# A change to a kernel

A Trainium2 kernel in raw Bass. Each change is traced through the code before it is run; then its result is given, and at the end why.

## The inputs

From the reference program:

~~~python
kernel_name = 'mk_conv_preact_d2_conv_nchw768_r2_e7c208'
~~~

The reference program's inputs, by name, type and shape:

~~~text
x: float32 [16, 384, 32, 32]
L0_conv_offset: float32 [48, 2]
~~~

## The kernel

This version passes the check below.

~~~python
import numpy as np
import concourse.bass as bass
from concourse import mybir
from contextlib import ExitStack
FP32 = mybir.dt.float32
FP16 = mybir.dt.float16
INT32 = mybir.dt.int32
ALU = mybir.AluOpType
ACT = mybir.ActivationFunctionType
AX = mybir.AxisListType
BATCH, CHANNELS, HEIGHT, WIDTH = 16, 384, 32, 32
PIXELS = HEIGHT * WIDTH
OFFSETS = 48
BIND = CHANNELS // OFFSETS
PX_SCALE = 64.0
CT = CHANNELS // 128
GROUP = CHANNELS // 32
EPS = 1e-5
TARGET = 512
ROUND = 12582912.0
FAR = 31.5
HALF_SCALE = 256.0
RING = 12
EXTRA = BATCH - RING
DEEP = 3
FAST = 9
TAPS_X, TAPS_Y = WIDTH, 6
MORE_LINKS = 33
CHUNKS = 8
LATE_PATCH = {4: (0, 1), 5: (2,), 6: (3,), 7: (4, 5)}
SUM_PAIRS = [(a, b) for a in range(CT) for b in range(CT) if abs(a - b) <= 1]
CLUSTER = 8
CLUSTERS = OFFSETS // CLUSTER
SP_CLUSTERS, ACT_CLUSTERS = (0, 1, 2), (5, 4, 3)
POOL_LOW = range(3, BATCH, 2)
G_IOTA, G_DX, G_DY, G_NEAR = 0, 48, 83, 92
G_ROW = G_NEAR + 44
G_COL = G_ROW + CHUNKS
G_EYE = G_COL + 1
G_SUM = G_EYE + 128
G_END = G_SUM + 128 * len(SUM_PAIRS)
def geometry_constants():
    g = np.zeros((128, G_END), np.float32)
    p = np.arange(128)
    yi, xi = p // WIDTH, p % WIDTH
    g[:, G_IOTA:G_IOTA + OFFSETS] = np.arange(OFFSETS)
    g[:, G_DX:G_DX + 32] = xi[:, None] - np.arange(32)[None]
    g[:, G_DX + 32:G_DX + 35] = [-1, 0, 1]
    g[:, G_DY:G_DY + 6] = yi[:, None] - np.arange(6)[None] + 1
    g[:, G_DY + 6:G_DY + 9] = [-1, 0, 1]
    g[:, G_NEAR:G_NEAR + 44] = np.abs(g[:, G_DX:G_DX + 44]) <= 1
    g[:, G_ROW:G_ROW + CHUNKS] = 4 * np.arange(CHUNKS)[None] + yi[:, None]
    g[:, G_COL] = xi
    g[:, G_EYE:G_EYE + 128] = np.eye(128)
    for n, (a, b) in enumerate(SUM_PAIRS):
        g[:, G_SUM + 128 * n:G_SUM + 128 * (n + 1)] = (128 * b + p[:, None]) // GROUP == (128 * a + p[None]) // GROUP
    return g
def hadamard_constants():
    h = np.array([[1.0]], np.float32)
    while h.shape[0] < 128:
        h = np.block([[h, h], [h, -h]])
    return np.concatenate([h, -h], axis=1).astype(np.float16)
def place_of(i):
    return (i - EXTRA) % RING
def blocks_in(u):
    return (FAST - u + DEEP - 1) // DEEP
def build(nc, x_pad, offset, geo, had, out):
    ds = bass.ds
    x1_rows = nc.dram_tensor("x1_rows", [CHANNELS, BATCH * PIXELS], FP32).ap()
    stat_rows = nc.dram_tensor("stat_rows", [CHANNELS, BATCH * 2], FP32).ap()
    gn_rows = nc.dram_tensor("gn_rows", [CHANNELS, BATCH * 2], FP32).ap()
    x_bcp = x_pad[:, PIXELS:PIXELS + CHANNELS * PIXELS].rearrange("b (t c n) -> b c t n", t=CT, c=128)
    out_v = out.rearrange("b (t c) h w -> b c t (h w)", t=CT)
    ctx = ExitStack()
    with ctx:
        def sb(name, shape, dt=FP32):
            return ctx.enter_context(nc.sbuf_tensor(name, shape, dt))
        def sem(name):
            return ctx.enter_context(nc.semaphore(name))
        ring = sb("ring", [128, CT, RING, PIXELS])
        blk = sb("blk", [128, 2 * DEEP, PIXELS])
        parts = sb("parts", [128, 2, 2, CT, PIXELS], FP16)
        geo_sb = sb("geo_sb", [128, G_END])
        had_sb = sb("had_sb", [128, 2, 128], FP16)
        off_sb = sb("off_sb", [128, 2 * OFFSETS])
        px = sb("px", [128, 5, OFFSETS])
        wk = sb("wk", [128, 6, OFFSETS])
        rank = sb("rank", [128, OFFSETS])
        scrap = sb("scrap", [128, 4])
        count_f = sb("count_f", [128, 1])
        count_i = sb("count_i", [128, 1], INT32)
        sel = sb("sel", [128, FAST, 5])
        taps = sb("taps", [128, FAST, 44])
        norm = sb("norm", [128, FAST, 2])
        view = sb("view", [128, FAST, CHUNKS + 1])
        place_f = sb("place_f", [128, FAST, 3])
        place = sb("place", [128, FAST, 3], INT32)
        rows = sb("rows", [128, OFFSETS + CLUSTERS], INT32)
        halfstat = sb("halfstat", [128, 4, CT - 1, 2, 6])
        pivot = sb("pivot", [128, BATCH])
        sums = sb("sums", [128, 2, BATCH])
        stat = sb("stat", [128, CT, BATCH, 2])
        gn = sb("gn", [128, CT, BATCH, 2])
        tmp = sb("tmp", [128, 3, CT, BATCH])
        moment = sb("moment", [128, CT, BATCH])
        blk_gn = sb("blk_gn", [128, FAST, 2])
        blk_half = sb("blk_half", [128, DEEP, 2, 6])
        blk_stat = sb("blk_stat", [128, DEEP, 2])
        early = parts[:, :, :, :, :].rearrange("p a b c d -> p (a b c d)").bitcast(FP32)
        wide = early[:, 0:OFFSETS * OFFSETS]
        flip = early[:, 0:2 * PIXELS].rearrange("p (u j c) -> p u j c", u=2, c=128)
        conv_w = early[:, OFFSETS * OFFSETS:OFFSETS * OFFSETS + FAST * TAPS_Y * TAPS_X]\
            .rearrange("p (k y x) -> p k y x", k=FAST, y=TAPS_Y)
        ps = [ctx.enter_context(nc.psum_tensor(f"ps{n}", [128, 2, 512], FP32)) for n in range(4)]
        load_done = [sem(f"load_done{n}") for n in range(4)]
        const_in = sem("const_in")
        dve_link = sem("dve_link")
        stat_done = sem("stat_done")
        sum_stat_done = sem("sum_stat_done")
        rank_done = sem("rank_done")
        place_done = sem("place_done")
        exp_in = sem("exp_in")
        exp_done = sem("exp_done")
        conv_w_done = sem("conv_w_done")
        sum_in = sem("sum_in")
        sum_done = sem("sum_done")
        std_in = sem("std_in")
        std_done = sem("std_done")
        gn_done = sem("gn_done")
        x_in = [sem(f"x_in{u}") for u in range(DEEP)]
        shift_in = [sem(f"shift_in{u}") for u in range(DEEP)]
        gn_in = [sem(f"gn_in{k}") for k in range(FAST)]
        centred = sem("centred")
        flipped = sem("flipped")
        flip_masked = sem("flip_masked")
        convolved = sem("convolved")
        x1_done = sem("x1_done")
        blk_stat_done = sem("blk_stat_done")
        blk_out = [sem(f"blk_out{u}") for u in range(DEEP)]
        xn_done = [sem(f"xn_done{t}") for t in range(CT)]
        mixed = [sem(f"mixed_{name}") for name in ("a", "b")]
        high_done = [sem(f"high_done_{name}") for name in ("a", "b", "w")]
        low_done = [sem(f"low_done_{name}") for name in ("a", "b", "w")]
        product_done = sem("product_done")
        result_done = sem("result_done")
        store_done = [sem(f"store_done{u}") for u in range(2)]
        reload_done = sem("reload_done")
        patch_done = sem("patch_done")
        late_patch_done = sem("late_patch_done")
        stat_patched = sem("stat_patched")
        gn_out = sem("gn_out")
        stat_out = sem("stat_out")
        more_link = sem("more_link")
        more_placed = sem("more_placed")
        more_exp_in = sem("more_exp_in")
        more_exp_done = sem("more_exp_done")
        more_conv_w = sem("more_conv_w")
        more_in = sem("more_in")
        more_centred = sem("more_centred")
        more_flipped = sem("more_flipped")
        more_masked = sem("more_masked")
        more_convolved = sem("more_convolved")
        more_ready = sem("more_ready")
        more_out = sem("more_out")
        more_patched = sem("more_patched")
        block = ctx.enter_context(nc.Block())
        def bc(ap, shape):
            return ap.broadcast_to(shape)
        def first_tile(n):
            return blk[:, n % 2, :]
        def last_tile(n):
            return blk[:, 2 + n % 2, :]
        middle, sum_a = blk[:, 4, :], blk[:, 5, :]
        def mix_a(eng, n):
            eng.wait_ge(xn_done[0], n + 1)
            eng.wait_ge(xn_done[2], n + 1)
            if n >= 1:
                eng.wait_ge(low_done[0], n)
            eng.tensor_tensor(sum_a, first_tile(n), last_tile(n), ALU.add).then_inc(mixed[0], 1)
        def mix_b(eng, n):
            eng.wait_ge(mixed[0], n + 1)
            eng.tensor_tensor(last_tile(n), first_tile(n), last_tile(n), ALU.subtract).then_inc(mixed[1], 1)
        def low(eng, n, s, source):
            eng.wait_ge(high_done[s], n + 1)
            if n >= 2:
                eng.wait_ge(product_done, CT * (n - 1))
            eng.tensor_tensor(parts[:, n % 2, 1, s, :], source, parts[:, n % 2, 0, s, :], ALU.subtract).then_inc(low_done[s], 1)
        def patch(eng, clusters, first, count, signal, ready=None):
            def row_of(n):
                return eng.value_load(rows[0:1, n:n + 1], min_val=0, max_val=CHANNELS - BIND)
            def fetch(f, row):
                tile, part = BIND * f // 128, BIND * f % 128
                eng.dma_start(ring[part:part + BIND, tile, 0:count, :],
                              x1_rows[ds(row, BIND), first * PIXELS:(first + count) * PIXELS]
                              .rearrange("c (b n) -> c b n", n=PIXELS)).then_inc(signal, 16)
            for cluster in clusters:
                members = range(CLUSTER * cluster, CLUSTER * (cluster + 1))
                if ready is None:
                    for f in members:
                        fetch(f, row_of(f))
                else:
                    with eng.If(row_of(OFFSETS + cluster) < FAST * BIND):
                        for f in members:
                            row = row_of(f)
                            with eng.If(row < FAST * BIND):
                                ready()
                                fetch(f, row)
        def fast_blocks_out(eng):
            for u in range(DEEP):
                eng.wait_ge(blk_out[u], 32 * blocks_in(u))
        def patch_kept(eng, clusters, active):
            with eng.If(active > FAST):
                eng.wait_ge(more_out, 32 * (OFFSETS - FAST))
                fast_blocks_out(eng)
                patch(eng, clusters, EXTRA, RING, more_patched)
                eng.wait_ge(more_patched, 16 * OFFSETS)
            patch(eng, clusters, EXTRA, RING, patch_done, lambda: fast_blocks_out(eng))
        @block.sync
        def _(sp):
            sp.dma_start(off_sb[:, :], bc(offset.rearrange("(a f) k -> a (f k)", a=1), [128, 2 * OFFSETS])).then_inc(const_in, 16)
            sp.dma_start(geo_sb[:, :], geo).then_inc(const_in, 16)
            sp.dma_start(had_sb[:, :, :], had.rearrange("p (s n) -> p s n", s=2)).then_inc(const_in, 16)
            for i in range(BATCH):
                if i >= 4:
                    sp.wait_ge(load_done[i % 4], 16 * (i // 4))
                if i >= RING:
                    sp.wait_ge(stat_done, i - RING + 1)
                    sp.wait_ge(sum_stat_done, i - RING + 1)
                sp.dma_start(ring[:, :, place_of(i), :], x_bcp[i]).then_inc(load_done[i % 4], 16)
            def fetch_shifted(k):
                at = sp.value_load(place[0:1, k, 2:3], min_val=1, max_val=PIXELS * (CHANNELS - BIND + 2) - 1)
                if k >= DEEP:
                    sp.wait_ge(flipped, k - DEEP + 1)
                sp.dma_start(blk[:, DEEP + k % DEEP, :],
                             x_pad[:, ds(at, BIND * PIXELS)].rearrange("b (c n) -> b c n", c=BIND)).then_inc(shift_in[k % DEEP], 16)
            def fetch_plain(k):
                at = sp.value_load(place[0:1, k, 1:2], min_val=PIXELS, max_val=PIXELS * (CHANNELS - BIND + 1))
                if k >= DEEP:
                    sp.wait_ge(blk_out[k % DEEP], 32 * (k // DEEP))
                sp.dma_start(blk[:, k % DEEP, :],
                             x_pad[:, ds(at, BIND * PIXELS)].rearrange("b (c n) -> b c n", c=BIND)).then_inc(x_in[k % DEEP], 16)
            def fetch_gn(k):
                at = sp.value_load(place[0:1, k, 0:1], min_val=0, max_val=CHANNELS - BIND)
                sp.dma_start(blk_gn[:, k, :], gn_rows[ds(at, BIND), :].rearrange("c (b k) -> b c k", k=2)).then_inc(gn_in[k], 16)
            sp.wait_ge(place_done, 1)
            for k in range(DEEP):
                fetch_shifted(k)
                fetch_plain(k)
            sp.wait_ge(gn_done, 1)
            sp.dma_start(gn_rows.rearrange("(t c) n -> c t n", t=CT), gn[:, :, :, :].rearrange("c t b k -> c t (b k)")).then_inc(gn_out, 16)
            sp.wait_ge(gn_out, 16)
            for k in range(DEEP):
                fetch_gn(k)
            for k in range(DEEP, FAST + 1):
                if k < FAST:
                    fetch_gn(k)
                    fetch_shifted(k)
                if k > DEEP:
                    fetch_plain(k - 1)
            active = sp.value_load(count_i[0:1, 0:1], min_val=0, max_val=OFFSETS)
            with sp.If(active > FAST):
                for u in range(DEEP):
                    sp.wait_ge(blk_out[u], 32 * blocks_in(u))
                with sp.Fori(FAST, OFFSETS) as k:
                    m = k - FAST
                    sp.wait_ge(more_placed, 1)
                    sp.sem_clear(more_placed)
                    c_at = sp.value_load(place[0:1, 0, 0:1], min_val=0, max_val=CHANNELS - BIND)
                    x_at = sp.value_load(place[0:1, 0, 1:2], min_val=PIXELS, max_val=PIXELS * (CHANNELS - BIND + 1))
                    s_at = sp.value_load(place[0:1, 0, 2:3], min_val=1, max_val=PIXELS * (CHANNELS - BIND + 2) - 1)
                    sp.dma_start(blk[:, 0, :], x_pad[:, ds(x_at, BIND * PIXELS)].rearrange("b (c n) -> b c n", c=BIND)).then_inc(more_in, 16)
                    sp.dma_start(blk[:, DEEP, :], x_pad[:, ds(s_at, BIND * PIXELS)].rearrange("b (c n) -> b c n", c=BIND)).then_inc(more_in, 16)
                    sp.dma_start(blk_gn[:, 0, :], gn_rows[ds(c_at, BIND), :].rearrange("c (b k) -> b c k", k=2)).then_inc(more_in, 16)
                    sp.wait_ge(more_ready, m + 1)
                    sp.dma_start(x1_rows[ds(k * BIND, BIND), :].rearrange("c (b n) -> b c n", b=BATCH), blk[:, 0, :]).then_inc(more_out, 16)
                    sp.dma_start(stat_rows[ds(c_at, BIND), :].rearrange("c (b k) -> b c k", k=2), blk_stat[:, 0, :]).then_inc(more_out, 16)
            def store(i):
                n = i - EXTRA
                sp.wait_ge(result_done, CT * (n + 1))
                if n >= 2:
                    sp.wait_ge(store_done[n % 2], 16 * (n // 2))
                sp.dma_start(out_v[i % BATCH], ring[:, :, place_of(i), :]).then_inc(store_done[n % 2], 16)
            def reload(j):
                sp.wait_ge(store_done[j % 2], 16 * (j // 2 + 1))
                sp.dma_start(ring[:, :, j, :], x_bcp[j]).then_inc(reload_done, 16)
            patch_kept(sp, SP_CLUSTERS, active)
            for n in range(BATCH):
                if n == EXTRA:
                    reload(n - 1)
                store(n + EXTRA)
                if 1 <= n < EXTRA:
                    reload(n - 1)
                if n in LATE_PATCH:
                    if n == min(LATE_PATCH):
                        with sp.If(active > FAST):
                            sp.wait_ge(reload_done, 16 * EXTRA)
                            patch(sp, range(CLUSTERS), 0, EXTRA, more_patched)
                            sp.wait_ge(more_patched, 16 * 2 * OFFSETS)
                    patch(sp, LATE_PATCH[n], 0, EXTRA, late_patch_done, lambda: sp.wait_ge(reload_done, 16 * EXTRA))
            for u in range(2):
                sp.wait_ge(store_done[u], 16 * (BATCH // 2))
        @block.gpsimd
        def _(pool):
            def leave(k, u):
                c_at = pool.value_load(place[0:1, k, 0:1], min_val=0, max_val=CHANNELS - BIND)
                pool.wait_ge(x1_done, k + 1)
                pool.dma_start(x1_rows[BIND * k:BIND * (k + 1), :].rearrange("c (b n) -> b c n", b=BATCH), blk[:, u, :]).then_inc(blk_out[u], 16)
                pool.wait_ge(blk_stat_done, k + 1)
                pool.dma_start(stat_rows[ds(c_at, BIND), :].rearrange("c (b k) -> b c k", k=2), blk_stat[:, u, :]).then_inc(blk_out[u], 16)
            pool.wait_ge(rank_done, 1)
            pool.wait_ge(place_done, 1)
            pool.wait_ge(stat_out, 16)
            for k in range(FAST):
                leave(k, k % DEEP)
            active = pool.value_load(count_i[0:1, 0:1], min_val=0, max_val=OFFSETS)
            fast_blocks_out(pool)
            with pool.If(active > FAST):
                pool.wait_ge(more_out, 32 * (OFFSETS - FAST))
            pool.dma_start(stat[:, :, :, :].rearrange("p t b k -> p t (b k)"),
                          stat_rows.rearrange("(t c) n -> c t n", t=CT)).then_inc(stat_patched, 16)
            for n in range(1, BATCH):
                mix_a(pool, n)
                mix_b(pool, n)
                if n in POOL_LOW:
                    low(pool, n, 2, middle)
        @block.scalar
        def _(act):
            act.wait_ge(exp_in, 1)
            act.activation(taps[:, :, :], taps[:, :, :], ACT.Exp, scale=-2.0).then_inc(exp_done, 1)
            for i in range(BATCH):
                act.wait_ge(load_done[i % 4], 16 * (i // 4 + 1))
                image = ring[:, CT - 1, place_of(i), :]
                if i >= 2:
                    act.wait_ge(sum_stat_done, i - 1)
                unused = [ps[2 * (i % 2) + n][:, :, :].rearrange("p a n -> p (a n)") for n in range(2)]
                act.activation(pivot[:, i:i + 1], image[:, 0:1], ACT.Copy)
                act.activation(unused[0], image, ACT.Identity,
                               bias=image[:, 0:1], scale=-1.0, accum_out=sums[:, 0, i:i + 1])
                act.activation(unused[1], image, ACT.Square,
                               bias=image[:, 0:1], scale=-1.0, accum_out=sums[:, 1, i:i + 1]).then_inc(sum_stat_done, 1)
            act.wait_ge(std_in, 1)
            act.activation(tmp[:, 1, :, :], tmp[:, 1, :, :], ACT.Sqrt).then_inc(std_done, 1)
            def centre(k, u):
                act.wait_ge(shift_in[u], 16 * (k // DEEP + 1))
                act.wait_ge(gn_in[k], 16)
                act.activation(blk[:, DEEP + u, :], blk[:, DEEP + u, :], ACT.Identity,
                               bias=blk_gn[:, k, 0:1], scale=1.0).then_inc(centred, 1)
            act.wait_ge(gn_done, 1)
            act.dma_start(stat_rows.rearrange("(t c) n -> c t n", t=CT), stat[:, :, :, :].rearrange("c t b k -> c t (b k)")).then_inc(stat_out, 16)
            for k in range(FAST):
                centre(k, k % DEEP)
            active = act.value_load(count_i[0:1, 0:1], min_val=0, max_val=OFFSETS)
            with act.If(active > FAST):
                with act.Fori(FAST, OFFSETS) as k:
                    m = k - FAST
                    act.wait_ge(more_exp_in, m + 1)
                    act.activation(taps[:, 0:1, :], taps[:, 0:1, :], ACT.Exp, scale=-2.0).then_inc(more_exp_done, 1)
                    act.wait_ge(more_in, 48 * m + 48)
                    act.activation(blk[:, DEEP, :], blk[:, DEEP, :], ACT.Identity,
                                   bias=blk_gn[:, 0, 0:1], scale=1.0).then_inc(more_centred, 1)
            patch_kept(act, ACT_CLUSTERS, active)
            act.wait_ge(std_in, 2)
            act.activation(tmp[:, 1, :, :], tmp[:, 1, :, :], ACT.Sqrt).then_inc(std_done, 1)
            act.wait_ge(gn_done, 2)
            def normalise(n, t, target):
                i = n + EXTRA
                act.activation(target, ring[:, t, place_of(i), :], ACT.Identity,
                               bias=gn[:, t, i % BATCH, 1:2], scale=gn[:, t, i % BATCH, 0:1]).then_inc(xn_done[t], 1)
            def outer_tiles(n):
                if n == RING:
                    act.wait_ge(late_patch_done, 16 * FAST)
                if n >= 2:
                    act.wait_ge(mixed[1], n - 1)
                normalise(n, 0, first_tile(n))
                if n >= 2:
                    act.wait_ge(low_done[1], n - 1)
                normalise(n, 2, last_tile(n))
            def middle_tile(n):
                if n >= 1:
                    act.wait_ge(low_done[2], n)
                normalise(n, 1, middle)
                if n >= 2:
                    act.wait_ge(product_done, CT * (n - 1))
                act.wait_ge(xn_done[1], n + 1)
                high(n, 2, middle)
            def high_a(n):
                act.wait_ge(mixed[0], n + 1)
                high(n, 0, sum_a)
            def high_b(n):
                act.wait_ge(mixed[1], n + 1)
                high(n, 1, last_tile(n))
            def high(n, s, source):
                act.activation(parts[:, n % 2, 0, s, :], source, ACT.Copy).then_inc(high_done[s], 1)
            act.wait_ge(patch_done, 16 * FAST)
            outer_tiles(0)
            middle_tile(0)
            for n in range(BATCH):
                if n == 0:
                    high_a(n)
                if n + 1 < BATCH:
                    outer_tiles(n + 1)
                if n > 0:
                    high_a(n)
                high_b(n)
                if n + 1 < BATCH:
                    middle_tile(n + 1)
        @block.tensor
        def _(pe):
            pe.wait_ge(const_in, 48)
            def group_sums(turn):
                for step in range(2):
                    pe.wait_ge(sum_in, 2 * turn + step + 1)
                    for n, (a, b) in enumerate(SUM_PAIRS):
                        last = pe.matmul(ps[0][:, step, BATCH * a:BATCH * (a + 1)],
                                         geo_sb[:, G_SUM + 128 * n:G_SUM + 128 * (n + 1)],
                                         stat[:, b, :, 0] if step == 0 else moment[:, b, :],
                                         start=(n == 0), stop=(n == len(SUM_PAIRS) - 1))
                    last.then_inc(sum_done, 1)
            group_sums(0)
            pe.wait_ge(gn_done, 1)
            pe.wait_ge(conv_w_done, 1)
            eye = geo_sb[:, G_EYE:G_EYE + 128]
            def transpose_block(pixels, shifted):
                for j in range(CHUNKS):
                    last = pe.transpose(pixels[:, j // 4, 128 * (j % 4):128 * (j % 4 + 1)],
                                        shifted[:, 128 * j:128 * (j + 1)], eye)
                return last
            def convolve_block(sums, pixels, weights):
                for bank in range(2):
                    seen = 16 * bank
                    for j in range(3 * bank, 3 * bank + 5):
                        lo = max(4 * j - 1, 16 * bank)
                        hi = min(4 * j + 5, 16 * bank + 16)
                        for a, b in ((lo, seen), (seen, hi)):
                            if a < b:
                                last = pe.matmul(sums[:, bank, 32 * (a - 16 * bank):32 * (b - 16 * bank)],
                                                 pixels[:, j, :], weights[:, a - (4 * j - 1):b - (4 * j - 1), :],
                                                 start=(j == 3 * bank), stop=(j == 3 * bank + 4 and b == hi))
                        seen = hi
                return last
            def transposes(k):
                pe.wait_ge(centred, k + 1)
                if k >= 2:
                    pe.wait_ge(flip_masked, k - 1)
                transpose_block(ps[k % 2], blk[:, DEEP + k % DEEP, :]).then_inc(flipped, 1)
            def convolve(k):
                pe.wait_ge(flip_masked, k + 1)
                if k >= 2:
                    pe.wait_ge(x1_done, k - 1)
                convolve_block(ps[2 + k % 2], flip[:, k % 2], conv_w[:, k]).then_inc(convolved, 1)
            transposes(0)
            for k in range(FAST):
                if k + 1 < FAST:
                    transposes(k + 1)
                convolve(k)
            pe.wait_ge(rank_done, 1)
            active = pe.value_load(count_i[0:1, 0:1], min_val=0, max_val=OFFSETS)
            with pe.If(active > FAST):
                pe.wait_ge(x1_done, FAST)
                with pe.Fori(FAST, OFFSETS) as k:
                    m = k - FAST
                    pe.wait_ge(more_centred, m + 1)
                    transpose_block(ps[0], blk[:, DEEP, :]).then_inc(more_flipped, 1)
                    pe.wait_ge(more_masked, m + 1)
                    pe.wait_ge(more_conv_w, m + 1)
                    convolve_block(ps[2], flip[:, 1], conv_w[:, 0]).then_inc(more_convolved, 1)
            group_sums(1)
            operands = (((0, 0), (2, 0)), ((0, 0), (2, 1)), ((2, 0), (1, 0)))
            for n in range(BATCH):
                for m in range(CT):
                    if CT * n + m >= 4:
                        pe.wait_ge(result_done, CT * n + m - 3)
                    sums = ps[(CT * n + m) % 4]
                    for at, (s, sign) in enumerate(operands[m]):
                        pe.wait_ge(low_done[s], n + 1)
                        for h in range(2):
                            for part in range(2):
                                last = pe.matmul(sums[:, h, :], had_sb[:, sign, :],
                                                 parts[:, n % 2, part, s, 512 * h:512 * (h + 1)],
                                                 start=(at == 0 and part == 0), stop=(at == 1 and part == 1))
                    last.then_inc(product_done, 1)
        @block.vector
        def _(dve):
            links = [0]
            def link(ins):
                links[0] += 1
                ins.then_inc(dve_link, 1)
                dve.wait_ge(dve_link, links[0])
            dve.wait_ge(const_in, 48)
            iota = geo_sb[:, G_IOTA:G_IOTA + OFFSETS]
            off_v = off_sb[:, :].rearrange("p (f k) -> p k f", k=2)
            o, rnd = wk[:, 0:2, :], px[:, 1:3, :]
            link(dve.tensor_scalar(o, off_v, PX_SCALE, 64.0, ALU.mult, ALU.min))
            link(dve.tensor_scalar(o, o, -64.0, None, ALU.max))
            link(dve.tensor_scalar(wk[:, 2:4, :], o, ROUND, None, ALU.add))
            link(dve.tensor_scalar(rnd, wk[:, 2:4, :], ROUND, None, ALU.subtract))
            link(dve.tensor_tensor(px[:, 3:5, :], o, rnd, ALU.subtract))
            dve.tensor_copy(px[:, 0, :], iota)
            link(dve.tensor_tensor(wk[:, 4:6, :], rnd, rnd, ALU.mult))
            link(dve.tensor_scalar(wk[:, 4:6, :], wk[:, 4:6, :], FAR * FAR, None, ALU.is_lt))
            link(dve.tensor_tensor(wk[:, 0, :], wk[:, 4, :], wk[:, 5, :], ALU.mult))
            link(dve.tensor_reduce(count_f[:, :], wk[:, 0, :], AX.X, ALU.add))
            dve.tensor_copy(count_i[:, :], count_f[:, :])
            link(dve.scalar_tensor_tensor(wk[:, 1, :], wk[:, 0, :], -float(OFFSETS), iota, ALU.mult, ALU.add))
            wide_v = wide.rearrange("p (f g) -> p f g", f=OFFSETS)
            full = [128, OFFSETS, OFFSETS]
            link(dve.tensor_tensor(wide_v, bc(wk[:, 1:2, :], full),
                                   bc(wk[:, 1, :].rearrange("p (f o) -> p f o", o=1), full), ALU.is_lt))
            link(dve.tensor_reduce(rank[:, :], wide_v, AX.X, ALU.add))
            link(dve.tensor_scalar(wk[:, 0, :], rank[:, :], float(BIND), None, ALU.mult))
            link(dve.tensor_reduce(wk[:, 1, 0:CLUSTERS], wk[:, 0, :].rearrange("p (a b) -> p a b", b=CLUSTER), AX.X, ALU.min))
            dve.tensor_copy(rows[:, 0:OFFSETS], wk[:, 0, :])
            dve.tensor_copy(rows[:, OFFSETS:], wk[:, 1, 0:CLUSTERS]).then_inc(rank_done, 1)
            def slot_parameters(slot_ids, n, link, placed, exp_in, exp_done, exp_count, weighed):
                keep = slice(0, n)
                shape = [128, n, OFFSETS]
                hit = wide[:, 0:n * OFFSETS].rearrange("p (k f) -> p k f", k=n)
                pick = wide[:, n * OFFSETS:2 * n * OFFSETS].rearrange("p (k f) -> p k f", k=n)
                rank_v = rank[:, :].rearrange("p (o f) -> p o f", o=1)
                link(dve.tensor_tensor(hit, bc(rank_v, shape), bc(slot_ids, shape), ALU.is_equal))
                for v in range(5):
                    link(dve.tensor_tensor(pick, hit, bc(px[:, v:v + 1, :], shape), ALU.mult))
                    link(dve.tensor_reduce(sel[:, keep, v], pick, AX.X, ALU.add))
                f, dx, dy = sel[:, keep, 0:1], sel[:, keep, 1:2], sel[:, keep, 2:3]
                link(dve.tensor_scalar(place_f[:, keep, 0:1], f, float(BIND), None, ALU.mult))
                link(dve.tensor_scalar(place_f[:, keep, 1:2], f, float(BIND * PIXELS), float(PIXELS), ALU.mult, ALU.add))
                link(dve.scalar_tensor_tensor(place_f[:, keep, 2:3], dy, -float(WIDTH), dx, ALU.mult, ALU.subtract))
                link(dve.tensor_scalar(place_f[:, keep, 2:3], place_f[:, keep, 2:3], 1.0 - PIXELS, PIXELS - 1.0, ALU.max, ALU.min))
                link(dve.tensor_tensor(place_f[:, keep, 2:3], place_f[:, keep, 2:3], place_f[:, keep, 1:2], ALU.add))
                dve.tensor_copy(place[:, keep, :], place_f[:, keep, :]).then_inc(placed, 1)
                link(dve.tensor_tensor(taps[:, keep, 0:35], bc(geo_sb[:, G_DX:G_DX + 35].rearrange("p (o d) -> p o d", o=1), [128, n, 35]),
                                       bc(sel[:, keep, 3:4], [128, n, 35]), ALU.add))
                link(dve.tensor_tensor(taps[:, keep, 35:44], bc(geo_sb[:, G_DY:G_DY + 9].rearrange("p (o d) -> p o d", o=1), [128, n, 9]),
                                       bc(sel[:, keep, 4:5], [128, n, 9]), ALU.add))
                dve.tensor_tensor(taps[:, keep, :], taps[:, keep, :], taps[:, keep, :], ALU.mult).then_inc(exp_in, 1)
                link(dve.tensor_tensor(view[:, keep, 0:CHUNKS], bc(geo_sb[:, G_ROW:G_ROW + CHUNKS].rearrange("p (o d) -> p o d", o=1), [128, n, CHUNKS]),
                                       bc(dy, [128, n, CHUNKS]), ALU.subtract))
                link(dve.tensor_tensor(view[:, keep, CHUNKS:], bc(geo_sb[:, G_COL:G_COL + 1].rearrange("p (o d) -> p o d", o=1), [128, n, 1]),
                                       dx, ALU.subtract))
                link(dve.tensor_scalar(view[:, keep, :], view[:, keep, :], 15.5, None, ALU.subtract))
                link(dve.tensor_tensor(view[:, keep, :], view[:, keep, :], view[:, keep, :], ALU.mult))
                link(dve.tensor_scalar(view[:, keep, :], view[:, keep, :], 256.0, None, ALU.is_lt))
                link(dve.tensor_tensor(view[:, keep, 0:CHUNKS], view[:, keep, 0:CHUNKS], bc(view[:, keep, CHUNKS:], [128, n, CHUNKS]), ALU.mult))
                dve.wait_ge(exp_done, exp_count)
                link(dve.tensor_tensor(taps[:, keep, :], taps[:, keep, :],
                                       bc(geo_sb[:, G_NEAR:G_NEAR + 44].rearrange("p (o d) -> p o d", o=1), [128, n, 44]), ALU.mult))
                link(dve.tensor_reduce(norm[:, keep, 0:1], taps[:, keep, 32:35], AX.X, ALU.add))
                link(dve.tensor_reduce(norm[:, keep, 1:2], taps[:, keep, 41:44], AX.X, ALU.add))
                link(dve.reciprocal(norm[:, keep, :], norm[:, keep, :]))
                link(dve.tensor_tensor(taps[:, keep, 0:32], taps[:, keep, 0:32], bc(norm[:, keep, 0:1], [128, n, 32]), ALU.mult))
                link(dve.tensor_tensor(taps[:, keep, 35:41], taps[:, keep, 35:41], bc(norm[:, keep, 1:2], [128, n, 6]), ALU.mult))
                link(dve.tensor_tensor(conv_w[:, keep, :, :],
                                       bc(taps[:, keep, 35:41].rearrange("p k (y o) -> p k y o", o=1), [128, n, 6, 32]),
                                       bc(taps[:, keep, 0:32].rearrange("p k (o x) -> p k o x", o=1), [128, n, 6, 32]), ALU.mult))
                dve.tensor_copy(norm[:, keep, :], norm[:, keep, :]).then_inc(weighed, 1)
            def slot_ids(k, n):
                return geo_sb[:, ds(G_IOTA + k, n)].rearrange("p (k o) -> p k o", o=1)
            slot_parameters(slot_ids(0, FAST), FAST, link, place_done, exp_in, exp_done, 1, conv_w_done)
            def combine(i):
                dve.wait_ge(stat_done, i + 1)
                for t in range(CT - 1):
                    last = dve.bn_aggr(stat[:, t, i, :], halfstat[:, i % 4, t, :, :].rearrange("p h s -> p (h s)"))
                return last
            for i in range(BATCH):
                dve.wait_ge(load_done[i % 4], 16 * (i // 4 + 1))
                for t in range(CT - 1):
                    for h in range(2):
                        last = dve.bn_stats(halfstat[:, i % 4, t, h, :], ring[:, t, place_of(i), 512 * h:512 * (h + 1)])
                last.then_inc(stat_done, 1)
                if i >= 1:
                    combine(i - 1)
            link(combine(BATCH - 1))
            dve.wait_ge(sum_stat_done, BATCH)
            deviation, second_moment = tmp[:, 1, 0, :], tmp[:, 2, 0, :]
            link(dve.tensor_scalar(deviation, sums[:, 0, :], 1.0 / PIXELS, None, ALU.mult))
            dve.tensor_tensor(stat[:, CT - 1, :, 0], pivot[:, :], deviation, ALU.subtract)
            link(dve.tensor_tensor(second_moment, deviation, deviation, ALU.mult))
            link(dve.scalar_tensor_tensor(stat[:, CT - 1, :, 1], sums[:, 1, :], 1.0 / PIXELS, second_moment, ALU.mult, ALU.subtract))
            def groupnorm(turn, second):
                mean = stat[:, :, :, 0]
                var = stat[:, :, :, 1]
                dve.memset(scrap[:, 0:1], 0.0).then_inc(sum_in, 1)
                dve.wait_ge(sum_done, 2 * turn + 1)
                group_mean, variance, rstd = (tmp[:, n, :, :] for n in range(3))
                def summed(step):
                    return ps[0][:, step, 0:CT * BATCH].rearrange("p (t b) -> p t b", t=CT)
                link(dve.tensor_scalar(group_mean, summed(0), 1.0 / GROUP, None, ALU.mult))
                link(dve.tensor_tensor(moment[:, :, :], mean, group_mean, ALU.subtract))
                link(dve.tensor_tensor(moment[:, :, :], moment[:, :, :], moment[:, :, :], ALU.mult))
                dve.tensor_tensor(moment[:, :, :], moment[:, :, :], var, ALU.add).then_inc(sum_in, 1)
                dve.wait_ge(sum_done, 2 * turn + 2)
                dve.tensor_scalar(variance, summed(1), 1.0 / GROUP, EPS, ALU.mult, ALU.add).then_inc(std_in, 1)
                dve.wait_ge(std_done, turn + 1)
                link(dve.reciprocal(rstd, variance))
                first, other = gn[:, :, :, 0], gn[:, :, :, 1]
                if not second:
                    dve.tensor_scalar(first, group_mean, -1.0, None, ALU.mult)
                    link(dve.tensor_copy(other, rstd))
                else:
                    link(dve.tensor_scalar(first, rstd, HALF_SCALE, None, ALU.mult))
                    link(dve.scalar_tensor_tensor(other, group_mean, -1.0, first, ALU.mult, ALU.mult))
                dve.memset(scrap[:, 1:2], 0.0).then_inc(gn_done, 1)
            groupnorm(0, False)
            def mask_pixels(pixels, shifted, k):
                return dve.tensor_tensor(pixels, shifted[:, :, :].rearrange("p a (j c) -> p (a j) c", c=128),
                                         bc(view[:, k, 0:CHUNKS].rearrange("p (j o) -> p j o", o=1), [128, CHUNKS, 128]), ALU.mult)
            def add_displaced(x1, sums, rstd):
                return dve.scalar_tensor_tensor(x1, sums[:, :, :].rearrange("p a n -> p (a n)"), rstd, x1, ALU.mult, ALU.add)
            def mask_block(k):
                dve.wait_ge(flipped, k + 1)
                if k >= 2:
                    dve.wait_ge(convolved, k - 1)
                mask_pixels(flip[:, k % 2], ps[k % 2], k).then_inc(flip_masked, 1)
            def add_block(k):
                u = k % DEEP
                dve.wait_ge(convolved, k + 1)
                dve.wait_ge(x_in[u], 16 * (k // DEEP + 1))
                add_displaced(blk[:, u, :], ps[2 + k % 2], blk_gn[:, k, 1:2]).then_inc(x1_done, 1)
                dve.wait_ge(x1_done, k + 1)
                for h in range(2):
                    last = dve.bn_stats(blk_half[:, u, h, :], blk[:, u, 512 * h:512 * (h + 1)])
                link(last)
                dve.bn_aggr(blk_stat[:, u, :], blk_half[:, u, :, :].rearrange("p h s -> p (h s)")).then_inc(blk_stat_done, 1)
            mask_block(0)
            for k in range(FAST):
                if k + 1 < FAST:
                    mask_block(k + 1)
                add_block(k)
            active = dve.value_load(count_i[0:1, 0:1], min_val=0, max_val=OFFSETS)
            with dve.If(active > FAST):
                dve.wait_ge(convolved, FAST)
                for u in range(DEEP):
                    dve.wait_ge(blk_out[u], 32 * blocks_in(u))
                with dve.Fori(FAST, OFFSETS) as k:
                    m = k - FAST
                    step = [0]
                    def more(ins):
                        step[0] += 1
                        ins.then_inc(more_link, 1)
                        dve.wait_ge(more_link, MORE_LINKS * m + step[0])
                    slot_parameters(slot_ids(k, 1), 1, more, more_placed, more_exp_in, more_exp_done, m + 1, more_conv_w)
                    dve.wait_ge(more_flipped, m + 1)
                    mask_pixels(flip[:, 1], ps[0], 0).then_inc(more_masked, 1)
                    dve.wait_ge(more_convolved, m + 1)
                    more(add_displaced(blk[:, 0, :], ps[2], blk_gn[:, 0, 1:2]))
                    for h in range(2):
                        last = dve.bn_stats(blk_half[:, 0, h, :], blk[:, 0, 512 * h:512 * (h + 1)])
                    more(last)
                    dve.memset(scrap[:, 2:3], 0.0)
                    dve.bn_aggr(blk_stat[:, 0, :], blk_half[:, 0, :, :].rearrange("p h s -> p (h s)")).then_inc(more_ready, 1)
                    dve.wait_ge(more_out, 32 * m + 32)
                    dve.memset(scrap[:, 3:4], 0.0)
                    assert step[0] == MORE_LINKS, step[0]
            dve.wait_ge(stat_patched, 16)
            groupnorm(1, True)
            def result(n, m):
                i = n + EXTRA
                dve.wait_ge(product_done, CT * n + m + 1)
                dve.scalar_tensor_tensor(ring[:, m, place_of(i), :], ps[(CT * n + m) % 4][:, :, :].rearrange("p a n -> p (a n)"),
                                         1.0 / (HALF_SCALE * float(np.sqrt(TARGET))), ring[:, m, place_of(i), :],
                                         ALU.mult, ALU.add).then_inc(result_done, 1)
            mix_a(dve, 0)
            mix_b(dve, 0)
            low(dve, 0, 2, middle)
            for n in range(BATCH):
                low(dve, n, 0, sum_a)
                if n >= 1:
                    result(n - 1, 1)
                low(dve, n, 1, last_tile(n))
                if n >= 1:
                    result(n - 1, 2)
                if n + 1 < BATCH and n + 1 not in POOL_LOW:
                    low(dve, n + 1, 2, middle)
                result(n, 0)
            for m in range(1, CT):
                result(BATCH - 1, m)
def kernel(x, L0_conv_offset):
    import concourse.bacc as bacc
    from concourse.bass_utils import run_bass_kernel_spmd
    x = np.ascontiguousarray(x)
    x_pad = np.zeros((BATCH, (CHANNELS + 2) * PIXELS), x.dtype)
    x_pad[:, PIXELS:PIXELS * (CHANNELS + 1)] = x.reshape(BATCH, -1)
    arrays = {"x_pad": x_pad, "offset": np.ascontiguousarray(L0_conv_offset),
              "geo": geometry_constants(), "had": hadamard_constants()}
    nc = bacc.Bacc("TRN2", target_bir_lowering=False, num_devices=1)
    args = [nc.dram_tensor(name, a.shape, mybir.dt.from_np(a.dtype), kind="ExternalInput").ap() for name, a in arrays.items()]
    out = nc.dram_tensor("out", (BATCH, CHANNELS, HEIGHT, WIDTH), FP32, kind="ExternalOutput").ap()
    build(nc, *args, out)
    r = run_bass_kernel_spmd(nc, [arrays], core_ids=[0])
    return r.results[0]["out"]
~~~

## The check

Each version is built for the chip and then run in the instruction-level simulator with its race detector on. The run must end, and the outputs must be finite and agree with the reference within bounds. A version can fail by a data race, a semaphore race, a deadlock, NaN or inf, wrong values, a read of memory that it has not written, or a refusal by the build. The simulator fills memory that was never written with NaN and refuses most reads of bytes that still belong to an earlier tile.

## Change 1, to the kernel above

~~~diff
--- before.py
+++ after.py
@@ -79,21 +79,18 @@
             return ctx.enter_context(nc.semaphore(name))
         ring = sb("ring", [128, CT, RING, PIXELS])
         blk = sb("blk", [128, 2 * DEEP, PIXELS])
+        other_a = sb("other_a", [128, PIXELS])
         parts = sb("parts", [128, 2, 2, CT, PIXELS], FP16)
         geo_sb = sb("geo_sb", [128, G_END])
         had_sb = sb("had_sb", [128, 2, 128], FP16)
         off_sb = sb("off_sb", [128, 2 * OFFSETS])
-        px = sb("px", [128, 5, OFFSETS])
-        wk = sb("wk", [128, 6, OFFSETS])
         rank = sb("rank", [128, OFFSETS])
         scrap = sb("scrap", [128, 4])
         count_f = sb("count_f", [128, 1])
         count_i = sb("count_i", [128, 1], INT32)
         sel = sb("sel", [128, FAST, 5])
-        taps = sb("taps", [128, FAST, 44])
         norm = sb("norm", [128, FAST, 2])
         view = sb("view", [128, FAST, CHUNKS + 1])
-        place_f = sb("place_f", [128, FAST, 3])
         place = sb("place", [128, FAST, 3], INT32)
         rows = sb("rows", [128, OFFSETS + CLUSTERS], INT32)
         halfstat = sb("halfstat", [128, 4, CT - 1, 2, 6])
@@ -111,6 +108,14 @@
         flip = early[:, 0:2 * PIXELS].rearrange("p (u j c) -> p u j c", u=2, c=128)
         conv_w = early[:, OFFSETS * OFFSETS:OFFSETS * OFFSETS + FAST * TAPS_Y * TAPS_X]\
             .rearrange("p (k y x) -> p k y x", k=FAST, y=TAPS_Y)
+        spare = OFFSETS * OFFSETS + FAST * TAPS_Y * TAPS_X
+        px = early[:, spare:spare + 5 * OFFSETS].rearrange("p (v f) -> p v f", v=5)
+        spare += 5 * OFFSETS
+        wk = early[:, spare:spare + 6 * OFFSETS].rearrange("p (v f) -> p v f", v=6)
+        spare += 6 * OFFSETS
+        taps = early[:, spare:spare + FAST * 44].rearrange("p (k d) -> p k d", k=FAST)
+        spare += FAST * 44
+        place_f = early[:, spare:spare + FAST * 3].rearrange("p (k d) -> p k d", k=FAST)
         ps = [ctx.enter_context(nc.psum_tensor(f"ps{n}", [128, 2, 512], FP32)) for n in range(4)]
         load_done = [sem(f"load_done{n}") for n in range(4)]
         const_in = sem("const_in")
@@ -170,13 +175,15 @@
             return blk[:, n % 2, :]
         def last_tile(n):
             return blk[:, 2 + n % 2, :]
-        middle, sum_a = blk[:, 4, :], blk[:, 5, :]
+        middle = blk[:, 4, :]
+        def sum_a(n):
+            return blk[:, 5, :] if n % 2 == 0 else other_a[:, :]
         def mix_a(eng, n):
             eng.wait_ge(xn_done[0], n + 1)
             eng.wait_ge(xn_done[2], n + 1)
-            if n >= 1:
-                eng.wait_ge(low_done[0], n)
-            eng.tensor_tensor(sum_a, first_tile(n), last_tile(n), ALU.add).then_inc(mixed[0], 1)
+            if n >= 2:
+                eng.wait_ge(low_done[0], n - 1)
+            eng.tensor_tensor(sum_a(n), first_tile(n), last_tile(n), ALU.add).then_inc(mixed[0], 1)
         def mix_b(eng, n):
             eng.wait_ge(mixed[0], n + 1)
             eng.tensor_tensor(last_tile(n), first_tile(n), last_tile(n), ALU.subtract).then_inc(mixed[1], 1)
@@ -318,6 +325,8 @@
                 pool.wait_ge(more_out, 32 * (OFFSETS - FAST))
             pool.dma_start(stat[:, :, :, :].rearrange("p t b k -> p t (b k)"),
                           stat_rows.rearrange("(t c) n -> c t n", t=CT)).then_inc(stat_patched, 16)
+            for s in range(2):
+                pool.wait_ge(high_done[s], 1)
             for n in range(1, BATCH):
                 mix_a(pool, n)
                 mix_b(pool, n)
@@ -385,7 +394,7 @@
                 high(n, 2, middle)
             def high_a(n):
                 act.wait_ge(mixed[0], n + 1)
-                high(n, 0, sum_a)
+                high(n, 0, sum_a(n))
             def high_b(n):
                 act.wait_ge(mixed[1], n + 1)
                 high(n, 1, last_tile(n))
@@ -663,7 +672,7 @@
             mix_b(dve, 0)
             low(dve, 0, 2, middle)
             for n in range(BATCH):
-                low(dve, n, 0, sum_a)
+                low(dve, n, 0, sum_a(n))
                 if n >= 1:
                     result(n - 1, 1)
                 low(dve, n, 1, last_tile(n))
~~~

### Trace

1. The diff, in order.
- New tensor `other_a` [128, 1024] FP32. The separate tensors `px`, `wk`, `taps`, `place_f` go.
- The same four names become views of `early`, the FP32 view over `parts`, placed after `conv_w`.
- `sum_a` becomes `sum_a(n)`: `blk[:, 5, :]` for even n, `other_a` for odd n.
- `mix_a` waits for `low_done[0] >= n - 1` from n = 2, instead of `>= n` from n = 1.
- Pool gains `wait_ge(high_done[s], 1)` for s = 0, 1 before its mix loop.
- `high_a` and DVE's `low(dve, n, 0, ...)` take `sum_a(n)`.

2. Does SBUF still fit? Per partition: `ring` 147456, `blk` 24576, `other_a` 4096, `parts` 24576, making 200704. `geo_sb`: G_END = 273 + 7·128 = 1169 words, 4676 bytes, giving 205380. `had_sb` 512, `off_sb` 384, `rank` 192, `scrap` 16, the counts 8: 206492. `sel` 180, `norm` 72, `view` 324, `place` 108, `rows` 216, `halfstat` 384: 207776. `pivot` 64, `sums` 128, `stat` 384, `gn` 384, `tmp` 576, `moment` 192: 209504. `blk_gn` 72, `blk_half` 144, `blk_stat` 24: 209744. The Trainium skill's SBUF page gives about 208 KiB usable. That leaves about 3,100 bytes, enough for rounding some thirty tensors to 32 bytes each. The net growth is 4096 − 3804 = 292 bytes.

3. Do the views fit in `early`? `parts` holds 12288 FP16, so 6144 FP32. `spare` starts at 2304 + 1728 = 4032. `px` is 4032–4271, `wk` 4272–4559, `taps` 4560–4955, `place_f` 4956–4982. None overlap each other. `wide` ends at 2304, `flip` at 2048 and `conv_w` at 4032, so nothing in the early phase touches them. `spare` is evaluated at each slice, so the later reassignments do not move the earlier views.

4. Are the views legal operands? Uses such as `px[:, 1:3, :]`, `wk[:, 1, :].rearrange(...)`, `taps[:, keep, 35:41]` slice a [128, v, f] access pattern with unit inner step. The partition comes from dim 0 with a step of one `parts` row. All starts are multiples of 4 bytes, as 4032·4 = 16128 shows for the first. ACT's Exp over `taps[:, :, :]` and `taps[:, 0:1, :]` stays inside 396 words. Each name is written before it is read: `wk` by the first `tensor_scalar`, `px` by `rnd`, the subtraction and the iota copy, `taps` and `place_f` in `slot_parameters`. The links around those are unchanged.

5. When does `parts` start to overwrite these views? In FP16 units, `px` to `place_f` cover 8064–9965. Index 6144 + 1024·(3·part + s) starts each n-odd plane: s = 1 high is 7168–8191, s = 2 high 8192–9215, s = 0 low 9216–10239. So the first overwrites belong to n = 1: `high(1, 2)`, `high(1, 1)`, `low(1, 0)`.
Is the additional block loop, which reads `px` on every trip, finished then? ACT writes nothing into `parts` before `act.wait_ge(gn_done, 2)`. That increment is DVE's last in `groupnorm(1, True)`, placed after the Fori and `stat_patched`. DVE's last reads of `taps` are linked, and its copy from `place_f` lies far ahead on the same in-order queue. ACT's own Exp was awaited by DVE through `exp_done` or `more_exp_done`. The overwrites are ordered on both the kept and the more path.

6. Does any other engine touch those bytes late? PE reads `conv_w` and `flip`, and passes `group_sums(1)` only after them, which is needed for the second `gn_done`. SP reads `place`, `rows` and `count_i`, which remain separate tensors. Pool's first write to `parts` is `low(3, 2)` at 11264–12287, beyond 9965. It also follows `high_done[2] >= 4`, hence the second `gn_done`.

7. Can the new `sum_a(n)` be overwritten under a reader? `mix_a(n)` writes the buffer last used by n − 2. Its readers are `high(n-2, 0, ...)` on ACT and `low(n-2, 0, ...)` on DVE.
- n = 1: `other_a`, never used before; no wait needed.
- n = 2: `blk[:, 5, :]`; wait `low_done[0] >= 1`, so `low(0, 0)` is complete, and that waited for `high_done[0] >= 1`.
- n = 8: wait `>= 7`, so lows 0 to 6 are complete.
- n = 15: wait `>= 14`, so `low(13, 0)` has finished with `other_a`.
Both readers are covered, the ACT one transitively. The Pool and ACT/DVE sides pick the same parity, since all call `sum_a(n)`.

8. What did the removed one-image wait order besides `sum_a`? First, tiles: `first_tile(n)` is rewritten by `normalise(n + 2, 0)` after `mixed[1] >= n + 1`, and `mix_b(n)` follows `mix_a(n)` by its `mixed[0]` wait. `last_tile(n)` is rewritten after `low_done[1] >= n + 1`. Reads by `mix_a` follow `xn_done[0]` and `xn_done[2]`. None of these depended on it.

9. Second, the handover of `mixed` from DVE to Pool. DVE increments both for n = 0, Pool for n ≥ 1. Without an order, Pool's first increment could satisfy DVE's `wait_ge(mixed[0], 1)` or ACT's. The new waits answer this: `high_done[0] >= 1` comes from `high_a(0)`, after ACT passed `mixed[0] >= 1`. `high_done[1] >= 1` comes from `high_b(0)`, after `mixed[1] >= 1`, which is DVE's `mix_b(0)`, itself past its wait on `mixed[0]`. Both DVE increments and all first waits precede Pool's first increment. The suspicion ends at those two lines.

10. Can Pool run ahead so that `mixed[0]` is n + 2 while ACT still waits for n + 1? Yes: `outer_tiles(n + 1)` comes before `high_a(n)`, so `mix_a(n + 1)` can finish first. The count only grows, and `mix_b(n)`'s wait orders `mix_a(n)` before `mix_a(n + 1)`. Any value of n + 1 or more therefore shows `mix_a(n)` complete, and the buffer `sum_a(n)` is not the one `mix_a(n + 1)` writes. `mix_a(n + 2)` is held by `low_done[0] >= n + 1`, so the overshoot is bounded. Pool's Q7 cores are not mutually ordered, as the Trainium skill's GPSIMD page warns, yet these operands keep their own partitions and the mix pair has a semaphore wait.

11. Is there a cycle at the start? ACT: `outer_tiles(0)`, `middle_tile(0)` have no wait on Pool. DVE does `mix_a(0)`, `mix_b(0)`. ACT does `high_a(0)`, `outer_tiles(1)` (no n ≥ 2 waits), `high_b(0)`. Pool is then released and mixes 1. DVE's `low(0, 2)`, `low(0, 0)`, `low(0, 1)` need only the n = 0 highs. ACT's `middle_tile(1)` needs `low_done[2] >= 1`; `outer_tiles(2)` needs `mixed[1] >= 1` and `low_done[1] >= 1`, all supplied. `high_a(1)` needs `mixed[0] >= 2` from Pool, which waits on nothing later. In the middle and at n = 15 the Pool wait is only weaker than before. Pool's `stat` DMA is issued before the new waits, so the second groupnorm is not held behind them.

12. Weighing. The riskiest accesses are the reuse of `px` and `taps` bytes by the n = 1 planes, closed by `act.wait_ge(gn_done, 2)`, and Pool's first mix without `low_done[0]`, closed by the two `high_done` waits. Space and bounds hold. The forecast is a pass.

Verdict before the run: it passes the check (chance of passing: 92 in 100).

### Result

The version passed the check.

## Why change 1 passed

A near version failed with a semaphore race:

~~~text
SemaphoreRace: Pool (I-3411) increments semaphore 146:mixed_b from 1 to 2 and is not ordered after Activation (I-4660)'s wait for it >= 1, which can be met by DVE (I-6281) (incremented it to 1) and also by this update: on hardware the wait may pass after either.
~~~

From that version to this one:

~~~diff
--- before.py
+++ after.py
@@ -326,9 +326,11 @@
             pool.dma_start(stat[:, :, :, :].rearrange("p t b k -> p t (b k)"),
                           stat_rows.rearrange("(t c) n -> c t n", t=CT)).then_inc(stat_patched, 16)
+            for s in range(2):
+                pool.wait_ge(high_done[s], 1)
             for n in range(1, BATCH):
                 mix_a(pool, n)
+                mix_b(pool, n)
                 if n in POOL_LOW:
                     low(pool, n, 2, middle)
-                mix_b(pool, n)
         @block.scalar
         def _(act):
~~~

The place most easily broken is the handover of `mixed[1]` from DVE (`mix_b(0)`) to Pool (`mix_b(1)`). The message gives the rule: a wait must not be satisfiable by either of two unordered increments.

In the starting kernel `mix_a(pool, 1)` waited for `low_done[0] >= 1`. DVE issues that `low` after `mix_b(dve, 0)`, so the increment to 1 came before Pool's. Change 1 drops that wait for n = 1.

What remains is `xn_done[0] >= 2` and `xn_done[2] >= 2`, which ACT's `outer_tiles(1)` gives before `high_b(0)`, and `mixed[0] >= 2`, which shows `mix_a(0)` done but not `mix_b(0)`. In the near version Pool could therefore raise `mixed_b` first. ACT's wait for >= 1, likely the one in `high_b(0)`, could pass while `mix_b(0)` was still rewriting `last_tile(0)`.

In the passing version `pool.wait_ge(high_done[s], 1)` with s = 1 is met only by `high_b(0)`, after that wait. For `mixed[0]` the `xn_done` waits already come after ACT's wait in `high_a(0)`, so s = 1 is the deciding trip. Moving `mix_b` ahead of `low` does not affect n = 1, since `POOL_LOW` starts at 3. No run of the move alone is shown.

On a chip. No chip run of this version is shown, and a pass in the simulator leaves that open.

The trace in hindsight. The forecast was right. Step 9 decided it: it names the DVE-to-Pool handover and closes it with the new `high_done` waits, of which s = 1 is the one that matters. One sentence of step 5 is false as written: ACT does write into `parts` before `act.wait_ge(gn_done, 2)`, since its Exp writes `taps`, now a view of `parts`. The step covers that Exp by DVE's waits on `exp_done` and `more_exp_done`, so its conclusion stands. The recount gives 209744 bytes, about 3,100 below the limit of about 208 KiB, and the views at 8064 to 9965 in FP16 units. The pass settles for the build and, on the paths that ran, for the simulator the doubts over space, the legality of the views, the reuse of `early` and a cycle at the start.

To carry over. When a buffer is doubled and its wait relaxed by one turn, check whether the old wait also ordered the first increments of a semaphore that passes from one engine to another, each semaphore on its own.
